# A change to a kernel

A Trainium2 kernel in Tile for eight cores. Each change is traced through the code before it is run; then its result is given, and at the end why.

## The inputs

From the reference program:

~~~python
kernel_name = 'mk_audio_tower_d1_tok_audfeat512_r4_6cce78'
~~~

The reference program's inputs, by name, type and shape, before any split over the cores:

~~~text
x: bfloat16 [64, 750, 128]
L0_tok_W: bfloat16 [128, 2048]
L0_tok_b: bfloat16 [128]
L0_attn_gamma: bfloat16 [128]
L0_attn_beta: bfloat16 [128]
L0_attn_wq1: bfloat16 [512, 128]
L0_attn_wqd: bfloat16 [512, 3]
L0_attn_wk1: bfloat16 [512, 128]
L0_attn_wkd: bfloat16 [512, 3]
L0_attn_wv1: bfloat16 [512, 128]
L0_attn_wvd: bfloat16 [512, 3]
L0_attn_wout: bfloat16 [128, 512]
L0_ffn_gate_weight: bfloat16 [16, 128]
L0_ffn_w1: bfloat16 [16, 512, 128]
L0_ffn_w2: bfloat16 [16, 128, 512]
~~~

## The kernel

This version passes the check below.

~~~python
import concourse.bass as bass
from concourse import mybir
ALU = mybir.AluOpType
ACTF = mybir.ActivationFunctionType
AX = mybir.AxisListType
BF = mybir.dt.bfloat16
F32 = mybir.dt.float32
I32 = mybir.dt.int32
U16 = mybir.dt.uint16
U32 = mybir.dt.uint32
H16 = mybir.dt.float16
AXES = ("core_a", "core_b", "hbm")
NB = 8
N = 93
G = 2
GT = 4 * N
TT = 124
NT = 6
E = 16
XW = 832
NEG = -3.0e38
def input_shard_spec():
    return {
        "x": (AXES, None, None),
        "L0_ffn_w1": (AXES, None, None),
        "L0_ffn_w2": (AXES, None, None),
    }
def bc(ap, axis, n):
    a = ap.unsqueeze(axis)
    shape = list(a.shape)
    shape[axis] = n
    return a.to_broadcast(shape)
def kernel(tc, ins, outs):
    nc = tc.nc
    x, out = ins["x"], outs[0]
    with tc.sbuf_pool(name="const", bufs=1) as C, tc.sbuf_pool(name="work", bufs=1) as S, \
            tc.psum_pool(name="ps", bufs=1) as PP:
        serial = [0]
        rot = {"A": [4, 5], "S": [0, 1, 2, 3], "O": [6, 7]}
        turn = {"A": 0, "S": 0, "O": 0}
        def bank(b, shape, dt, name):
            serial[0] += 1
            return PP.tile(shape, dt, offset=2048 * b, tag="%s_%d" % (name, serial[0]), name=name)
        def psX(x):
            def alloc(shape, dt, name):
                b = rot[x][turn[x] % len(rot[x])]
                turn[x] += 1
                return bank(b, shape, dt, name)
            return alloc
        psA, psS, psO = psX("A"), psX("S"), psX("O")
        def psB(*banks):
            left = list(banks)
            return lambda shape, dt, name: bank(left.pop(0), shape, dt, name)
        V, A, GP, PE = nc.vector, nc.scalar, nc.gpsimd, nc.tensor
        A.preload_act_table_set("natural_log_exp_and_others")
        order = tc.manual_schedule(engines={mybir.EngineType.PE, mybir.EngineType.DVE, mybir.EngineType.Activation,
                                          mybir.EngineType.Pool})
        order.__enter__()
        Wn = S.tile([128, 2048], BF, name="Wn", tag="Wn")
        xs = S.tile([128, 8, 1024], BF, name="xs", tag="big")
        def xload(q):
            nc.sync.dma_start(
                out=xs[0:93, 2 * q:2 * q + 2, :],
                in_=x[2 * q:2 * q + 2, 0:744, :].rearrange("b (c r) d -> c b (r d)", r=8))
        wd, wn = {}, {}
        for nm in ("q", "k", "v"):
            wd[nm] = S.tile([128, 4, 3], BF, name="w%sd" % nm)
            wn[nm] = S.tile([128, 4, 128], BF, name="w%sn" % nm)
        def wload(nm):
            nc.sync.dma_start(out=wn[nm][:], in_=ins["L0_attn_w%s1" % nm].rearrange("(t p) d -> p t d", p=128))
        def wdload(nm):
            nc.sync.dma_start(out=wd[nm][:], in_=ins["L0_attn_w%sd" % nm].rearrange("(t p) j -> p t j", p=128))
        xload(0)
        nc.sync.dma_start(out=xs[93:94, :, 0:768], in_=x[:, 744:750, :].rearrange("b (o r) d -> o b (r d)", o=1))
        nc.sync.dma_start(out=Wn[:], in_=ins["L0_tok_W"][:, :])
        xload(1)
        wdload("q")
        wdload("k")
        xload(2)
        vecs = S.tile([128, 3], BF, name="vecs")
        for i, nm in enumerate(("L0_tok_b", "L0_attn_gamma", "L0_attn_beta")):
            nc.sync.dma_start(out=vecs[:, i:i + 1], in_=ins[nm].rearrange("(p o) -> p o", o=1))
        xload(3)
        wload("q")
        wload("k")
        wdload("v")
        wload("v")
        w1n = S.tile([128, 2, 4, 128], BF, name="w1n")
        nc.sync.dma_start(out=w1n[:], in_=ins["L0_ffn_w1"].rearrange("e (p q) d -> p e q d", q=4))
        w2n = S.tile([128, 2, 512], BF, name="w2n")
        nc.sync.dma_start(out=w2n[:], in_=ins["L0_ffn_w2"].rearrange("e d f -> d e f"))
        won = S.tile([128, 512], BF, name="won")
        nc.sync.dma_start(out=won[:], in_=ins["L0_attn_wout"][:, :])
        gn = S.tile([16, 128], BF, name="gn")
        nc.sync.dma_start(out=gn[:], in_=ins["L0_ffn_gate_weight"][:, :])
        warm = C.tile([128, 512], BF, name="warm")
        V.memset(warm[:], 0.0)
        ident = C.tile([128, 128], BF, name="ident")
        GP.memset(ident[:], 1.0)
        GP.affine_select(out=ident[:], in_=ident[:], compare_op=ALU.is_equal, fill=0.0, base=0,
                         pattern=[[-1, 128]], channel_multiplier=1)
        iotaj = C.tile([128, N], F32, name="iotaj")
        GP.iota(iotaj[:], [[1, N]], base=0, channel_multiplier=0, allow_small_or_imprecise_dtypes=True)
        onesd = C.tile([128, 128], BF, name="onesd")
        V.memset(onesd[:], 1.0 / 128.0)
        ones = C.tile([128, 128], BF, name="ones")
        V.memset(ones[:], 1.0)
        onesh = C.tile([128, 64], H16, name="onesh")
        V.memset(onesh[:], 1.0)
        eps2 = C.tile([128, 1], F32, name="eps2")
        V.memset(eps2[:], 1e-10)
        mhalf = C.tile([TT, 3], F32, name="mhalf")
        GP.memset(mhalf[:], -0.5)
        pTr = [S.tile([128, GT], H16, name="pT%d" % i) for i in range(8)]
        for t in pTr:
            V.memset(t[:], 0.0)
        vt = [S.tile([128, 4, 512], H16, name="v%d" % g) for g in range(G)]
        identh = C.tile([128, 128], H16, name="identh")
        V.tensor_copy(identh[:], ident[:])
        identI = C.tile([128, 144], F32, name="identI")
        identf = identI[:, 0:128]
        V.tensor_copy(identf, ident[:])
        alib = C.tile([128, 8, N], H16, name="alib")
        for h in range(8):
            V.tensor_scalar_mul(alib[:, h, :], iotaj[:], float(2.0 ** -(h + 1)))
        er = C.tile([128, 4], F32, name="er")
        V.tensor_reduce(out=er[96:128], in_=identI[96:128, 96:112].rearrange("p (c b) -> p c b", b=4), axis=AX.X, op=ALU.add)
        dr = C.tile([32, 4], F32, name="dr")
        V.tensor_reduce(out=dr[:], in_=identI[0:32, 0:16].rearrange("p (c b) -> p b c", b=4), axis=AX.X, op=ALU.add)
        V.tensor_scalar_add(dr[:], dr[:], identI[0:32, 16:17])
        w1all = S.tile([128, 8, 1024], BF, name="w1all")
        w2all = S.tile([128, 8, 1024], BF, name="w2all")
        h2s = S.tile([TT, NT, 128], BF, name="h2s")
        h2all = S.tile([TT, 8, NT * 128], BF, name="h2all")
        rts = S.tile([48, 3 * TT + 4], BF, name="rts")
        rtall = S.tile([48, 8, 3 * TT + 4], BF, name="rtall")
        ysend = S.tile([16, 128], F32, name="ysend")
        yall = S.tile([128, 128], F32, name="yall")
        WT = S.tile([128, 16, 128], BF, name="WT", tag="WT")
        xT = [S.tile([128, 4, 8, 94], BF, name="xT%d" % g, tag="xT%d" % g) for g in range(G)]
        for g in range(G):
            GP.memset(xT[g][:, :, 6:8, 93:94], 0.0)
        xnT = [S.tile([128, 4, N + 2], H16, name="xnT%d" % g) for g in range(G)]
        h0T = [S.tile([128, 4 + GT], F32, name="h0T%d" % g) for g in range(G)]
        OT = {}
        for g in range(G):
            GP.memset(xnT[g][:, :, 0:2], 0.0)
            GP.memset(h0T[g][:, GT:], 0.0)
            for hh in range(4):
                OT[g, hh] = S.tile([128, 4 + GT], H16, name="OT%d%d" % (g, hh))
        cl = C.tile([128, 8, N], H16, name="cl")
        cr = [C.tile([128, 4, N], H16, name="cr%d" % i) for i in range(2)]
        bm = C.tile([128, 8, N], BF, name="bm")
        delta = C.tile([32, 4, N], H16, name="delta")
        vecf = C.tile([128, 3], F32, name="vecf")
        wdf = S.tile([128, 4, 3], F32, name="wdf")
        def warmup(n):
            ps = psA([128, 512], F32, "ps_warm")
            for _ in range(n):
                PE.matmul(ps[:], lhsT=warm[:, 0:128], rhs=warm[:], start=True, stop=True, skip_group_check=True)
        def perm(t):
            return t[:, 0:GT].rearrange("q (i p) -> q p i", i=3)
        def tokens(ap):
            return ap.rearrange("q (p i) -> q p i", i=3)
        Wv = Wn[:].rearrange("e (d p) -> e d p", p=16)
        cpy = {"V": V.tensor_copy, "A": A.copy}
        def wtrans(half, eng):
            ps = psS([128, 8, 128], BF, "ps_W")
            for p in range(8):
                PE.transpose(ps[:, p, :], Wv[:, :, half * 8 + p], ident[:])
            cpy[eng](WT[:, half * 8:half * 8 + 8, :], ps[:])
        def xtrans(b, eng):
            t = xT[b // 4][:, b % 4]
            ps = psS([128, 8, 94], BF, "ps_x")
            for r in range(8):
                k = 94 if r < 6 else 93
                PE.transpose(ps[:, r, 0:k], xs[0:k, b, r * 128:(r + 1) * 128], ident[0:k, 0:k])
            def evac():
                cpy[eng[0]](t[:, 0:6, :], ps[:, 0:6, :])
                cpy[eng[-1]](t[:, 6:8, 0:93], ps[:, 6:8, 0:93])
            return evac
        toks = {}
        def tok(g):
            toks[g] = psO([128, 4, N], F32, "ps_tok")
            for p in range(16):
                o, r = divmod(p, 8)
                PE.matmul(toks[g][:], lhsT=WT[:, p, :], rhs=xT[g][:, :, r, o:o + N], start=(p == 0), stop=(p == 15))
        lnst = {}
        def ln1a(g, later=False):
            psf = toks[g][:].rearrange("p a b -> p (a b)")
            h0b = S.tile([128, GT], BF, name="h0b", bufs=2)
            V.tensor_scalar_add(h0b[:], psf, vecf[:, 0:1])
            A.activation(perm(h0T[g]), tokens(psf), ACTF.Identity, bias=vecf[:, 0:1])
            def mean():
                pm = (psO if g else psA)([128, GT], F32, "ps_mean")
                PE.matmul(pm[:], lhsT=onesd[:], rhs=h0b[:], start=True, stop=True)
                lnst[g] = pm
            return mean if later else mean()
        def ln1b(g):
            pm = lnst[g]
            xc = S.tile([128, GT], F32, name="xc", bufs=2)
            V.tensor_sub(tokens(xc[:]), perm(h0T[g]), tokens(pm[:]))
            sq = S.tile([128, GT], BF, name="sq", bufs=2)
            A.activation(sq[:], xc[:], ACTF.Square)
            pv = (psO if g else psA)([128, GT], F32, "ps_var")
            PE.matmul(pv[:], lhsT=onesd[:], rhs=sq[:], start=True, stop=True)
            lnst[g] = xc, pv
        def ln1c(g):
            xc, pv = lnst[g]
            lnv = S.tile([128, GT], F32, name="lnv", bufs=2)
            A.activation(lnv[:], pv[:], ACTF.Ln, bias=eps2[:], scale=1.0 + 1e-5)
            A.activation(lnv[:], lnv[:], ACTF.Exp, scale=-0.5)
            lnst[g] = xc, lnv
        def ln1d(g):
            xc, lnv = lnst[g]
            V.tensor_mul(xc[:], xc[:], lnv[:])
            V.tensor_scalar(out=xnT[g][:, :, 2:N + 2], in0=xc[:].rearrange("p (b n) -> p b n", b=4),
                            scalar1=vecf[:, 1:2], scalar2=vecf[:, 2:3], op0=ALU.mult, op1=ALU.add)
        wT = {nm: [S.tile([128, 3, 128], H16, name="w%sT%d" % (nm, t)) for t in range(4)] for nm in ("q", "k")}
        wT["v"] = S.tile([128, 3, 512], H16, name="wvT")
        dgs = {}
        dgall = S.tile([128, 12, 3, 128], BF, name="dg", tag="dg")
        def diag(nm):
            for t in range(4):
                dg = dgall[:, 4 * "qkv".index(nm) + t]
                if nm == "q":
                    for j in range(3):
                        V.tensor_scalar(out=dg[:, j, :], in0=ident[:], scalar1=wdf[:, t, j:j + 1], scalar2=None,
                                        op0=ALU.mult)
                else:
                    GP.tensor_tensor(out=dg, in0=bc(ident[:], 1, 3), in1=bc(wd[nm][:, t, :], 2, 128), op=ALU.mult)
                dgs[nm, t] = dg
        def wprep(nm, t, eng, psP):
            ps = psP([128, 3, 128], F32, "ps_w")
            PE.matmul(ps[:], lhsT=wn[nm][:, t, :], rhs=dgs[nm, t], start=True, stop=True)
            return lambda: cpy[eng](wT[nm][:, :, t * 128:(t + 1) * 128] if nm == "v" else wT[nm][t][:], ps[:])
        qT, kT = {}, {}
        def qk(g, t, engs):
            for nm, dst, eng in (("q", qT, engs[0]), ("k", kT, engs[1])):
                ps = psA([128, 4, N], F32, "ps_qk")
                for j in range(3):
                    PE.matmul(ps[:], lhsT=wT[nm][t][:, j, :], rhs=xnT[g][:, :, j:j + N], start=(j == 0), stop=(j == 2))
                d = S.tile([128, 4, N], H16, name="%sT%d%d" % (nm, g, t))
                cpy[eng](d[:], ps[:])
                dst[g, t] = d
        def vproj(g, b, eng, psP=None):
            ps = (psP or psA)([N, 512], F32, "ps_v")
            for j in range(3):
                PE.matmul(ps[:], lhsT=xnT[g][:, b, j:j + N], rhs=wT["v"][:, j, :], start=(j == 0), stop=(j == 2))
            cpy[eng](vt[g][0:N, b, :], ps[:])
        negs = {}
        for g in range(G):
            for hf in range(2):
                negs[g, hf] = S.tile([N, 32], H16, name="negm%d%d" % (g, hf))
                GP.memset(negs[g, hf][:], 0.0)
                GP.memset(negs[g, hf][:, 16:17], 1.0)
        def rowmax(g, hf):
            pss = [psS([N, 512], F32, "ps_s") for _ in range(4)]
            for c in range(4):
                PE.matmul(pss[c][:, 0:GT].rearrange("p (b j) -> p b j", b=4), lhsT=ident[:, 0:N],
                          rhs=bc(bm[:, 4 * hf + c, :], 1, 4), start=True, stop=False, skip_group_check=True)
            for hh in range(2):
                for b in range(4):
                    for par in range(2):
                        pb = 64 * par
                        PE.matmul(pss[2 * hh + par][:, b * N:(b + 1) * N], lhsT=qT[g, 2 * hf + hh][pb:pb + 64, b, :],
                                  rhs=kT[g, 2 * hf + hh][pb:pb + 64, b, :], start=False, stop=(b == 3),
                                  skip_group_check=True)
            for c in range(4):
                V.tensor_reduce(out=negs[g, hf][:, 4 * c:4 * c + 4],
                                in_=pss[c][:, 0:GT].rearrange("p (b j) -> p b j", b=4),
                                axis=AX.X, op=ALU.max, negate=True)
        def rowmaxT(g, hf, psP=None):
            pt = (psP or psA)([32, N], H16, "ps_nm")
            PE.transpose(pt[:], negs[g, hf][:], identh[0:N, 0:N])
            V.tensor_tensor(out=cr[hf][96:128], in0=bc(pt[:], 1, 4), in1=delta[:], op=ALU.mult)
        def scores(g, hf):
            pss = [psS([N, 512], F32, "ps_st") for _ in range(4)]
            for c in range(4):
                PE.matmul(pss[c][:, 0:GT], lhsT=cl[:, 4 * hf + c, :], rhs=cr[hf][:].rearrange("p b j -> p (b j)"),
                          start=True, stop=False, skip_group_check=True)
            for hh in range(2):
                for b in range(4):
                    for par in range(2):
                        pb = 64 * par
                        PE.matmul(pss[2 * hh + par][:, b * N:(b + 1) * N], lhsT=kT[g, 2 * hf + hh][pb:pb + 64, b, :],
                                  rhs=qT[g, 2 * hf + hh][pb:pb + 64, b, :], start=False, stop=(b == 3),
                                  skip_group_check=True)
            for c in range(4):
                A.activation(pTr[4 * hf + c][0:N], pss[c][:, 0:GT], ACTF.Exp)
        def pv(g, hh, psP):
            pu = psP([128, 512], F32, "ps_u")
            po = psP([128, 512], F32, "ps_o")
            for par in range(2):
                pb = 64 * par
                PE.matmul(pu[pb:pb + 64, 0:GT], lhsT=onesh[:, 0:64], rhs=pTr[2 * hh + par][:],
                          start=True, stop=True, skip_group_check=True)
            for b in range(4):
                for par in range(2):
                    pb = 64 * par
                    h = 2 * hh + par
                    PE.matmul(po[pb:pb + 64, b * N:(b + 1) * N], lhsT=vt[g][:, b, h * 64:h * 64 + 64],
                              rhs=pTr[2 * hh + par][:, b * N:(b + 1) * N], start=True, stop=True,
                              skip_group_check=True)
            rec = S.tile([128, GT], F32, name="rec", bufs=3)
            A.activation(rec[:], pu[:, 0:GT], ACTF.Ln)
            A.activation(rec[:], rec[:], ACTF.Exp, scale=-1.0)
            return lambda: V.tensor_mul(perm(OT[g, hh]), tokens(po[:, 0:GT]), tokens(rec[:]))
        iota16 = C.tile([128, E], F32, name="iota16")
        xn2 = {}
        oh = S.tile([TT, 2, NT, E], F32, name="oh")
        M = [S.tile([TT, 3, E + 1], BF, name="M%d" % g) for g in range(G)]
        dl = S.tile([TT, NT], F32, name="dl")
        v8 = S.tile([TT, NT, 8], F32, name="v8")
        i8 = S.tile([TT, NT, 8], U32, name="i8")
        wog = S.tile([128, 4, 144], H16, name="wog")
        wlo = S.tile([128, 4, 16], H16, name="wlo")
        hps, rsts = {}, {}
        def begin(g, b):
            hps[g] = bank(b, [128, 3, 144], F32, "ps_h1")
            for i in range(3):
                PE.matmul(hps[g][:, i, :], lhsT=h0T[g][:, TT * i:TT * i + 128], rhs=identI[:], start=(i == 0), stop=False,
                          skip_group_check=True)
        def accum(g, t):
            for i in range(3):
                w = OT[g, t][:, TT * i:TT * i + 128]
                PE.matmul(hps[g][:, i, :], lhsT=w, rhs=wog[:, t, :], start=False, stop=False, skip_group_check=True)
                PE.matmul(hps[g][:, i, 128:144], lhsT=w, rhs=wlo[:, t, :], start=False, stop=(t == 3), skip_group_check=True)
        def gate(g):
            ks = slice(3 * g, 3 * g + 3)
            for i in range(3):
                V.max(v8[:, 3 * g + i, :], hps[g][0:TT, i, 128:144])
            for i in range(3):
                V.max_index(i8[:, 3 * g + i, :], v8[:, 3 * g + i, :], hps[g][0:TT, i, 128:144])
            V.tensor_tensor(out=oh[:, :, ks, :], in0=bc(bc(iota16[0:TT, :], 1, 3), 1, 2),
                            in1=bc(i8[:, ks, 0:2].rearrange("p k a -> p a k"), 3, E), op=ALU.is_equal)
            V.tensor_tensor(out=M[g][:, :, 1:E + 1], in0=oh[:, 0, ks, :], in1=oh[:, 1, ks, :], op=ALU.add)
        def ln2stats(g):
            st = S.tile([TT, 3, 6], F32, name="st", bufs=2)
            mv = S.tile([TT, 3, 2], F32, name="mv", bufs=2)
            for i in range(3):
                V.bn_stats(st[:, i, :], hps[g][0:TT, i, 0:128])
            return st, mv
        def ln2aggr(g, stmv):
            st, mv = stmv
            for i in range(3):
                V.bn_aggr(mv[:, i, :], st[:, i, :])
            rst = S.tile([TT, 3], F32, name="rst", bufs=2)
            GP.tensor_scalar_add(rst[:], mv[:, :, 1], 1e-5)
            GP.tensor_tensor(out=rst[:], in0=rst[:], in1=mhalf[:], op=ALU.pow)
            rsts[g] = mv, rst
        def ln2a(g):
            mv, rst = rsts[g]
            nmr = S.tile([TT, 3], F32, name="nmr", bufs=2)
            GP.tensor_tensor(out=nmr[:], in0=mv[:, :, 0], in1=rst[:], op=ALU.mult)
            GP.tensor_scalar_mul(nmr[:], nmr[:], -1.0)
            rsts[g] = mv, rst, nmr
        def ln2b(g, onV=False):
            mv, rst, nmr = rsts[g]
            for i in range(3):
                t = S.tile([TT, 128], H16, name="xn2_%d" % (3 * g + i))
                h = hps[g][0:TT, i, 0:128]
                if onV:
                    V.tensor_scalar(out=t[:], in0=h, scalar1=rst[:, i:i + 1], scalar2=nmr[:, i:i + 1], op0=ALU.mult, op1=ALU.add)
                else:
                    A.activation(t[:], h, ACTF.Identity, bias=nmr[:, i:i + 1], scale=rst[:, i:i + 1])
                xn2[3 * g + i] = t
        def ln2(g):
            ln2a(g)
            ln2b(g)
        def route(g):
            ks = slice(3 * g, 3 * g + 3)
            V.tensor_tensor(out=dl[:, ks], in0=v8[:, ks, 0], in1=v8[:, ks, 1], op=ALU.subtract)
            V.tensor_tensor(out=dl[:, ks], in0=dl[:, ks], in1=rsts[g][1][:], op=ALU.mult)
        GP.affine_select(out=bm[:], in_=alib[:], compare_op=ALU.is_ge, fill=NEG, base=0,
                         pattern=[[0, 8], [-1, N]], channel_multiplier=1)
        for t in cr:
            GP.memset(t[:], 0.0)
            GP.affine_select(out=t[:], in_=t[:], compare_op=ALU.is_ge, fill=-60000.0, base=0,
                             pattern=[[0, 4], [1, N]], channel_multiplier=-1)
        diag("k")
        GP.memset(vt[0][:], 0.0)
        diag("v")
        GP.memset(vt[1][:], 0.0)
        xg, win, indB, indS, offs, hot = {}, {}, {}, {}, {}, {}
        CH = ((0, 512), (512, 256))
        why = "a count of experts that end at or before the block, clamped to 0..15; a slot number, 0..744"
        for g in range(G):
            xg[g] = S.tile([128, XW], H16, name="xg%d" % g)
            indB[g] = S.tile([128, 6, E], BF, name="indB%d" % g)
            indS[g] = S.tile([128, 8, E], BF, name="indS%d" % g)
            GP.memset(xg[g][:, 768:XW], 0.0)
        def posmm(g, b):
            pp = bank(b, [128, 68], F32, "ps_pos")
            cum = pp[0:TT, 17:68]
            for k in range(3):
                PE.matmul(pp[:, 0:17], lhsT=ones[0:TT, :], rhs=M[g][:, k, :], start=(k == 0), stop=(k == 2),
                          skip_group_check=True)
            PE.matmul(cum, lhsT=Utri[0:TT, 0:TT], rhs=M[g][:].rearrange("p k e -> p (k e)"), start=False, stop=False,
                      skip_group_check=True)
            for k, q in ((1, 0), (2, 0), (2, 1)):
                PE.matmul(cum[:, 17 * k:17 * k + 17], lhsT=ones[0:TT, 0:TT], rhs=M[g][:, q, :], start=False,
                          stop=(q == 1), skip_group_check=True)
            return pp
        pk = {}
        def pos(g, pp):
            off = S.tile([128, 17], F32, name="off%d" % g)
            V.tensor_tensor_scan(out=off[:], data0=onesf[:], data1=pp[:, 0:17], initial=0.0, op0=ALU.mult, op1=ALU.add)
            offs[g] = off
            ps = S.tile([TT, 3, E], F32, name="pos%d" % g)
            V.tensor_tensor(out=ps[:], in0=pp[0:TT, 17:68].rearrange("p (k e) -> p k e", k=3)[:, :, 1:17],
                            in1=bc(off[0:TT, 0:16], 1, 3), op=ALU.add)
            tmp = S.tile([TT, 2, 3, E], F32, name="tmp%d" % g)
            V.tensor_tensor(out=tmp[:], in0=oh[:, :, 3 * g:3 * g + 3, :], in1=bc(ps[:], 1, 2), op=ALU.mult)
            pk[g] = S.tile([TT, 2, 3], F32, name="pk%d" % g)
            V.tensor_reduce(out=pk[g][:], in_=tmp[:], axis=AX.X, op=ALU.add)
        def blocks(g):
            le = S.tile([1, 11, E], F32, name="le%d" % g)
            V.tensor_tensor(out=le[:], in0=bc(offs[g][0:1, 1:17], 1, 11), in1=bc(blk[0:1, 1:12], 2, E), op=ALU.is_le)
            ebf = S.tile([1, 11], F32, name="ebf%d" % g)
            V.tensor_reduce(out=ebf[:], in_=le[:], axis=AX.X, op=ALU.add)
            eb = S.tile([1, 11], I32, name="eb%d" % g)
            V.tensor_scalar_min(eb[:], ebf[:], 15.0)
            offi = S.tile([1, E], I32, name="offi%d" % g)
            V.tensor_copy(offi[:], offs[g][0:1, 0:16])
            return eb, offi
        def inds(g, X):
            off, end = offs[g][:, 0:16], offs[g][:, 1:17]
            c1 = S.tile([128, 6, E], F32, name="c1", bufs=2)
            X.tensor_tensor(out=c1[:], in0=bc(slt[:], 2, E), in1=bc(off, 1, 6), op=ALU.subtract)
            X.tensor_single_scalar(c1[:], c1[:], 64.0, op=ALU.is_ge)
            c2 = S.tile([128, 6, E], F32, name="c2", bufs=2)
            X.tensor_tensor(out=c2[:], in0=bc(end, 1, 6), in1=bc(slt[:], 2, E), op=ALU.subtract)
            X.tensor_single_scalar(c2[:], c2[:], 0.0, op=ALU.is_gt)
            X.tensor_tensor(out=indB[g][:], in0=c1[:], in1=c2[:], op=ALU.mult)
            c3 = S.tile([128, E], F32, name="c3", bufs=2)
            X.tensor_tensor(out=c3[:], in0=end, in1=off, op=ALU.subtract)
            X.tensor_scalar(out=c3[:], in0=c3[:], scalar1=row64[:, 0:1], scalar2=None, op0=ALU.is_gt)
            X.tensor_tensor(out=indS[g][:], in0=pat[:], in1=bc(c3[:], 1, 8), op=ALU.mult)
        ENG = {"V": mybir.EngineType.DVE, "G": mybir.EngineType.Pool}
        engs = {"V": V, "G": GP}
        def regload(ap, n, top):
            return nc.values_load_multi_w_load_instructions(ap, engines=(ENG[n],), min_val=0, max_val=top,
                                                            skip_runtime_bounds_check_because=why)[1]
        wb = {}
        def weights(g, eb, lo=0, hi=11):
            if not wb:
                wb[0] = wb[1] = S.tile([128, 11, 512], BF, name="wb", tag="dg")
            r = regload(eb[0:1, lo:hi], "G", 15)
            for i in range(lo, hi):
                GP.tensor_copy(wb[g][:, i, :].bitcast(F32), w1f[:, bass.ds(r[i - lo], 1), :].bitcast(F32))
        def windows(g, offi, n, lo, hi):
            r = regload(offi[0:1, lo:hi], n, 744)
            for e in range(lo, hi):
                engs[n].tensor_copy(win[g][:, e, :], xg[g][:, bass.ds(r[e - lo], 64)])
        def onehots(g, c):
            lo, w = CH[c]
            if not hot:
                hot["big"] = S.tile([128, 2, 6, 512], H16, name="onehot", tag="big")
            big = hot["big"][:, (2 * g + c) % 2]
            for k in range(3):
                for a in range(2):
                    V.tensor_scalar(out=big[0:TT, 2 * k + a, 0:w], in0=iotaS[0:TT, lo:lo + w],
                                    scalar1=pk[g][:, a, k:k + 1], scalar2=None, op0=ALU.is_equal)
            hot[g, c] = big
        def gather(g, c, b):
            lo, w = CH[c]
            pg = bank(b, [128, 512], F32, "ps_xg")
            for k in range(3):
                for a in range(2):
                    PE.matmul(pg[:, 0:w], lhsT=xn2[3 * g + k][:], rhs=hot[g, c][0:TT, 2 * k + a, 0:w],
                              start=(k == 0 and a == 0), stop=(k == 2 and a == 1))
            def evac(eng):
                cpy[eng](xg[g][:, lo:lo + w], pg[:, 0:w])
            return evac
        w1f = w1all[:].rearrange("p r (e f) -> p (r e) f", e=2)
        def base(g, P, b):
            ps = bank(b, [128, 2, 512], F32, "ps_h")
            hb = S.tile([128, 2, 512], BF, name="hb", bufs=6)
            for u in range(2):
                for hf in range(2):
                    B = 4 * P + 2 * u + hf
                    PE.matmul(ps[64 * hf:64 * hf + 64, u, :], lhsT=xg[g][:, 64 * B:64 * B + 64],
                              rhs=wb[g][:, max(B - 1, 0), :], start=True, stop=True, skip_group_check=True)
            A.activation(hb[:], ps[:], ACTF.Silu)
            return [(hb[:, u, :], indB[g][:, 2 * P + u, :]) for u in range(2)]
        def starts(g, P, b):
            ps = bank(b, [128, 2, 512], F32, "ps_h")
            hb = S.tile([128, 2, 512], BF, name="hb", bufs=6)
            for u in range(2):
                for hf in range(2):
                    e = 4 * P + 2 * u + hf
                    PE.matmul(ps[64 * hf:64 * hf + 64, u, :], lhsT=win[g][:, e, :], rhs=w1f[:, e, :], start=True, stop=True,
                              skip_group_check=True)
            A.activation(hb[:], ps[:], ACTF.Silu)
            return [(hb[:, u, :], indS[g][:, 2 * P + u, :]) for u in range(2)]
        first = [True]
        def hsum(parts, last=False):
            for u, (hb, ind) in enumerate(parts):
                for q in range(4):
                    PE.matmul(phs[:, q, :], lhsT=hb[:, q * 128:(q + 1) * 128], rhs=ind,
                              start=first[0], stop=(last and u == 1), skip_group_check=True)
                    first[0] = False
        warmup(6)
        e0 = xtrans(0, "V")
        e1 = xtrans(1, "A")
        e0(); e1()
        wtrans(0, "V")
        wtrans(1, "A")
        e2 = xtrans(2, "V")
        e3 = xtrans(3, "VA")
        e2(); e3()
        V.tensor_scalar_mul(wdf[:], wd["q"][:], 0.125)
        V.tensor_copy(vecf[:], vecs[:])
        diag("q")
        tok(0)
        e4 = xtrans(4, "V")
        e5 = xtrans(5, "A")
        ln1a(0)
        e4(); e5()
        e6 = xtrans(6, "V")
        e7 = xtrans(7, "V")
        ln1b(0)
        e6()
        wq = [wprep("q", t, "VA"[t % 2], psO if t < 1 else psS) for t in range(4)]
        e7()
        ln1c(0)
        wq[0](); wq[1]()
        wk = [wprep("k", t, "AV"[t % 2], (psS, psA, psA, psS)[t]) for t in range(3)]
        ln1d(0)
        wq[2](); wq[3]()
        wk[0](); wk[1](); wk[2]()
        wk = wprep("k", 3, "V", psS)
        tok(1)
        wk()
        wins = S.tile([128, G, E, 64], H16, name="win", tag="WT")
        for g in range(G):
            win[g] = wins[:, g]
        for g in range(G):
            GP.memset(M[g][:], 0.0)
            for hh in range(4):
                GP.memset(OT[g, hh][:, GT:], 0.0)
        GP.iota(iota16[:], [[1, E]], base=0, channel_multiplier=0, allow_small_or_imprecise_dtypes=True)
        Utri = C.tile([128, 128], BF, name="Utri")
        GP.affine_select(out=Utri[:], in_=ones[:], compare_op=ALU.is_gt, fill=0.0, base=0,
                         pattern=[[1, 128]], channel_multiplier=-1)
        onesf = C.tile([128, 17], F32, name="onesf")
        GP.memset(onesf[:], 1.0)
        iotaS = C.tile([128, 768], U16, name="iotaS")
        GP.iota(iotaS[:], [[1, 768]], base=0, channel_multiplier=0)
        blk = C.tile([1, 12], F32, name="blk")
        GP.iota(blk[:], [[64, 12]], base=0, channel_multiplier=0, allow_small_or_imprecise_dtypes=True)
        slt = C.tile([128, 6], F32, name="slt")
        GP.iota(slt[:], [[128, 6]], base=0, channel_multiplier=1, allow_small_or_imprecise_dtypes=True)
        row64 = C.tile([128, 1], F32, name="row64")
        pat = C.tile([128, 8, E], F32, name="pat")
        GP.memset(pat[:], 1.0)
        for hf in range(2):
            r = slice(64 * hf, 64 * hf + 64)
            GP.iota(row64[r, :], [[0, 1]], base=0, channel_multiplier=1, allow_small_or_imprecise_dtypes=True)
            GP.affine_select(out=pat[r], in_=pat[r], compare_op=ALU.is_equal, fill=0.0, base=hf,
                             pattern=[[2, 8], [-1, E]], channel_multiplier=0)
        GP.memset(rts[:], 0.0)
        mean = ln1a(1, True)
        qk(0, 0, "VA")
        mean()
        qk(0, 1, "VA")
        ln1b(1)
        pwo = psS([128, 4, 128], BF, "ps_wo")
        for t in range(4):
            PE.transpose(pwo[:, t, :], won[:, t * 128:(t + 1) * 128], ident[:])
        gT = S.tile([128, 16], BF, name="gT")
        pgt = psS([128, 16], BF, "ps_g")
        PE.transpose(pgt[:], gn[:], ident[0:16, 0:16])
        V.tensor_copy(gT[:], pgt[:])
        pgm = psS([128, 16], F32, "ps_gm")
        PE.matmul(pgm[:], lhsT=onesd[:], rhs=gT[:], start=True, stop=True)
        V.tensor_copy(wog[:, :, 0:128], pwo[:])
        wonf = S.tile([128, 512], F32, name="wonf", tag="Wn")
        GP.tensor_copy(wonf[:], won[:])
        V.tensor_tensor(out=identI[:, 128:144], in0=gT[:], in1=pgm[:], op=ALU.subtract)
        V.tensor_copy(delta[:], bc(dr[:], 2, N))
        V.tensor_scalar_mul(cl[0:96], bc(ident[0:96, 0:N], 1, 8), 1024.0)
        ln1c(1)
        ln1d(1)
        rowmax(0, 0)
        wv = [wprep("v", t, "A", psO) for t in range(2)]
        for w in wv:
            w()
        wv = [wprep("v", t, "A", psO) for t in range(2, 4)]
        for w in wv:
            w()
        qk(0, 2, "AA")
        pw = psO([128, 4, 16], F32, "ps_wg")
        for t in range(4):
            PE.matmul(pw[:, t, :], lhsT=wonf[:, t * 128:(t + 1) * 128], rhs=identI[:, 128:144], start=(t == 0), stop=True,
                      skip_group_check=True)
        V.tensor_copy(wog[:, :, 128:144], pw[:])
        V.tensor_tensor(out=wlo[:], in0=pw[:], in1=wog[:, :, 128:144], op=ALU.subtract)
        qk(0, 3, "AA")
        rowmaxT(0, 0)
        for a in range(2):
            V.scalar_tensor_tensor(out=cl[96:128, 4 * a:4 * a + 4, :], in0=alib[96:128, 4 * a:4 * a + 4, :],
                                   scalar=identI[96:128, 112:113], in1=bc(er[96:128], 2, N),
                                   op0=ALU.mult, op1=ALU.add)
        pw1 = psO([128, 8, 128], BF, "ps_w1")
        for e in range(2):
            for q in range(4):
                PE.transpose(pw1[:, e * 4 + q, :], w1n[:, e, q, :], ident[:])
        rowmax(0, 1)
        pw2 = psO([128, 8, 128], BF, "ps_w2")
        w2v = w2n[:].rearrange("d e (p q) -> d e p q", q=4)
        for e in range(2):
            for q in range(4):
                PE.transpose(pw2[:, e * 4 + q, :], w2v[:, e, :, q], ident[:])
        w12 = S.tile([128, 2048], BF, name="w12", tag="xT0")
        w1s, w2s = w12[:, 0:1024], w12[:, 1024:2048]
        A.copy(w1s, pw1[:].rearrange("p a b -> p (a b)"))
        vproj(0, 0, "A")
        vproj(0, 1, "A")
        scores(0, 0)
        V.tensor_copy(w2s, pw2[:].rearrange("p a b -> p (a b)"))
        col = tc.collective(replica_groups=[list(range(8))], sems=6,
                            shared_outs=[w1all[:], w2all[:], h2all[:], rtall[:], yall[:]])
        cc = col.__enter__()
        s1, s2, s3, s4, s5, s6 = cc.sems
        n1 = cc.remote_dma_broadcast_einops(w1all[:], w1s, remote_sem=s1, repeat="R p f -> S p R f")
        n2 = cc.remote_dma_broadcast_einops(w2all[:], w2s, remote_sem=s2, repeat="R p f -> S p R f")
        cc.wait_inc(s1, n1, acquire=[w1all[:]])
        cc.wait_inc(s2, n2, acquire=[w2all[:]])
        rowmaxT(0, 1)
        vproj(0, 2, "V")
        vproj(0, 3, "V")
        qk(1, 0, "VA")
        scores(0, 1)
        o = pv(0, 0, psO)
        qk(1, 1, "VV")
        o()
        rowmax(1, 0)
        o = pv(0, 1, psO)
        qk(1, 2, "AA")
        o()
        qk(1, 3, "AV")
        o = pv(0, 2, psO)
        rowmaxT(1, 0)
        o()
        rowmax(1, 1)
        o = pv(0, 3, psO)
        rot["A"] = [5]
        vproj(1, 0, "A")
        scores(1, 0)
        o()
        rowmaxT(1, 1)
        begin(0, 4)
        for t in range(4):
            accum(0, t)
        vproj(1, 1, "V", psB(6))
        gate(0)
        vproj(1, 2, "A", psB(7))
        vproj(1, 3, "A")
        pp = posmm(0, 5)
        o = pv(1, 0, psB(6, 7))
        scores(1, 1)
        pos(0, pp)
        o()
        eb0, offi0 = blocks(0)
        sm = ln2stats(0)
        ln2aggr(0, sm)
        ln2a(0)
        o1 = pv(1, 1, psB(6, 7))
        begin(1, 3)
        accum(1, 0)
        o2 = pv(1, 2, psB(0, 1))
        onehots(0, 0)
        o1()
        weights(0, eb0)
        accum(1, 1)
        o3 = pv(1, 3, psB(6, 7))
        ln2b(0, True)
        o2()
        ev = gather(0, 0, 5)
        accum(1, 2)
        onehots(0, 1)
        o3()
        ev("A")
        accum(1, 3)
        A.preload_act_table_set("silu_and_others")
        ev = gather(0, 1, 2)
        ev("A")
        windows(0, offi0, "G", 0, 16)
        gate(1)
        V.tensor_copy(h2s[:, 0:3, :], hps[0][0:TT, :, 0:128])
        pp = posmm(1, 7)
        pb = [base(0, 0, 0)]
        sm = ln2stats(1)
        pos(1, pp)
        pb.append(base(0, 1, 4))
        ln2aggr(1, sm)
        ln2a(1)
        eb1, offi1 = blocks(1)
        pb.append(base(0, 2, 0))
        weights(1, eb1, 0, 11)
        onehots(1, 0)
        pb.append(starts(0, 0, 4))
        ln2b(1)
        inds(0, V)
        pb.append(starts(0, 1, 0))
        A.copy(h2s[:, 3:6, :], hps[1][0:TT, :, 0:128])
        phs = bank(6, [128, 4, E], F32, "ps_hs")
        ev = gather(1, 0, 2)
        ev("V")
        pb.append(starts(0, 2, 4))
        hsum(pb.pop(0))
        onehots(1, 1)
        n3 = cc.remote_dma_broadcast_einops(h2all[:], h2s[:].rearrange("p a b -> p (a b)"), remote_sem=s3,
                                            repeat="R p f -> S p R f")
        cc.wait_inc(s3, n3, acquire=[h2all[:]])
        hsum(pb.pop(0))
        hsum(pb.pop(0))
        pb.append(starts(0, 3, 0))
        ev = gather(1, 1, 7)
        ev("V")
        hsum(pb.pop(0))
        hsum(pb.pop(0))
        route(0)
        route(1)
        windows(1, offi1, "G", 0, 16)
        inds(1, V)
        sele = C.tile([128, 48], F32, name="sele")
        V.memset(sele[:], 0.0)
        for c in range(2):
            V.tensor_reduce(out=sele[:, 32 * c:32 * c + 16], in_=identf.rearrange("p (r e) -> p e r", r=8),
                            axis=AX.X, op=ALU.add)
        rw = S.tile([TT, 2, NT], F32, name="rw")
        th = S.tile([TT, NT], F32, name="th")
        R = S.tile([TT, NT, E], BF, name="R")
        r1 = S.tile([TT, 2, NT, E], F32, name="r1")
        A.activation(th[:], dl[:], ACTF.Tanh, scale=0.5)
        hs = S.tile([128, 4, E], BF, name="hs")
        w2f = w2all[:].rearrange("p r (e q d) -> p (r e) q d", e=2, q=4)
        py = None
        def hcopy(P):
            V.tensor_copy(hs[:, :, 4 * P:4 * P + 4], phs[:, :, 4 * P:4 * P + 4])
        def ypart(P):
            for e in range(4 * P, 4 * P + 4):
                for q in range(4):
                    PE.matmul(py[:, e:e + 1], lhsT=w2f[:, e, q, :], rhs=hs[:, q, e:e + 1], start=(q == 0), stop=(q == 3),
                              skip_group_check=True)
        seq = [(base, 0), (base, 1), (base, 2), (starts, 0), (starts, 1), (starts, 2), (starts, 3)]
        for n, (f, P) in enumerate(seq):
            pb.append(f(1, P, (2, 4, 0)[n % 3]))
            hsum(pb.pop(0))
            if n == 0:
                pcnt = bank(7, [48, 1], F32, "ps_cnt")
                for hf in range(2):
                    for g in range(G):
                        for k in range(3):
                            PE.matmul(pcnt[32 * hf:32 * hf + 16], lhsT=M[g][:, k, 1:17], rhs=ones[0:TT, 0:1],
                                      start=(g == 0 and k == 0), stop=(g == 1 and k == 2), skip_group_check=True)
                for hf in range(2):
                    V.tensor_copy(rts[32 * hf:32 * hf + 16, 3 * TT:3 * TT + 2].bitcast(F32), pcnt[32 * hf:32 * hf + 16])
            if n == 1:
                V.tensor_scalar(out=rw[:, 0, :], in0=th[:], scalar1=0.5, scalar2=0.5, op0=ALU.mult, op1=ALU.add)
                V.tensor_scalar(out=rw[:, 1, :], in0=th[:], scalar1=-0.5, scalar2=0.5, op0=ALU.mult, op1=ALU.add)
                V.tensor_tensor(out=r1[:], in0=oh[:], in1=bc(rw[:], 3, E), op=ALU.mult)
                V.tensor_tensor(out=R[:], in0=r1[:, 0], in1=r1[:, 1], op=ALU.add)
            if n == 3:
                pr = bank(7, [48, 3, TT], BF, "ps_rt")
                for k in range(NT):
                    g, i = divmod(k, 3)
                    PE.transpose(pr[32 * g:32 * g + 16, i, :], R[:, k, :], ident[0:TT, 0:TT])
                for g in range(2):
                    V.tensor_copy(rts[32 * g:32 * g + 16, 0:3 * TT], pr[32 * g:32 * g + 16].rearrange("p k t -> p (k t)"))
                n4 = cc.remote_dma_broadcast_einops(rtall[:], rts[:], remote_sem=s4, repeat="R p f -> S p R f")
                cc.wait_inc(s4, n4, acquire=[rtall[:]])
            if n == 5:
                py = bank(7, [128, E], F32, "ps_y")
                hcopy(0)
        hcopy(1)
        ypart(0)
        hsum(pb.pop(0))
        hcopy(2)
        ypart(1)
        hsum(pb.pop(0), last=True)
        hcopy(3)
        ypart(2)
        ypart(3)
        ysb = S.tile([128, E], F32, name="ysb")
        V.tensor_copy(ysb[:], py[:])
        pyt = bank(6, [16, 128], F32, "ps_yt")
        PE.transpose(pyt[:], ysb[:], identf)
        V.tensor_copy(ysend[:], pyt[:])
        n5 = cc.remote_dma_broadcast_einops(yall[:], ysend[:], remote_sem=s5, repeat="R p f -> S (R p) f")
        cc.wait_inc(s5, n5, acquire=[yall[:]])
        col.__exit__(None, None, None)
        cnt = S.tile([48, 1], F32, name="cnt")
        V.memset(cnt[:], 1.0)
        for c in range(2):
            r = slice(32 * c, 32 * c + 16)
            V.tensor_reduce(out=cnt[r], in_=rtall[r, :, 3 * TT:3 * TT + 2].bitcast(F32).rearrange("p r o -> p o r"),
                            axis=AX.X, op=ALU.add)
        V.tensor_scalar_max(cnt[:], cnt[:], 1.0)
        V.reciprocal(cnt[:], cnt[:])
        fbank = [0, 1, 2, 3, 4]
        def prefill(r):
            ps = bank(fbank[r % 5], [TT, 3, 128], F32, "ps_f0")
            PE.matmul(ps[:].rearrange("p a b -> p (a b)"), lhsT=ident[0:TT, 0:TT],
                      rhs=h2all[:, r, 0:384], start=True, stop=False, skip_group_check=True)
            return ps
        pre = {r: prefill(r) for r in range(5)}
        pym = bank(5, [48, 128], F32, "ps_ym")
        PE.matmul(pym[:], lhsT=sele[:], rhs=yall[:], start=True, stop=True)
        ym = S.tile([48, 128], BF, name="ym")
        V.tensor_scalar_mul(ym[:], pym[:], cnt[:, 0:1])
        ov = out.rearrange("(r g b) n d -> r g (b n) d", r=8, g=2)
        osb8 = S.tile([TT, 8, 2, 384], BF, name="osb", tag="big")
        for r in range(8):
            p0 = pre[r]
            p1 = bank((6, 7, 5)[r % 3], [TT, 3, 128], F32, "ps_f1")
            for i in range(3):
                PE.matmul(p0[:, i, :], lhsT=rtall[0:16, r, i * TT:(i + 1) * TT], rhs=ym[0:16, :], start=False,
                          stop=(i == 2), skip_group_check=True)
                PE.matmul(p1[:, i, :], lhsT=rtall[32:48, r, i * TT:(i + 1) * TT], rhs=ym[32:48, :], start=(i == 0),
                          stop=(i == 2), skip_group_check=True)
            osb = osb8[:, r]
            A.copy(osb[:, 0, :], p0[:].rearrange("p a b -> p (a b)"))
            V.tensor_tensor(out=osb[:, 1, :], in0=p1[:].rearrange("p a b -> p (a b)"), in1=h2all[:, r, 384:768],
                            op=ALU.add)
            if r == 0:
                for g in range(2):
                    nc.sync.dma_start(out=ov[r, g].rearrange("(p i) d -> p (i d)", i=3), in_=osb[:, g, :])
            else:
                nc.sync.dma_start(out=ov[r].rearrange("g (p i) d -> p g (i d)", i=3), in_=osb)
            if 2 <= r < 5:
                pre[r + 3] = prefill(r + 3)
        order.__exit__(None, None, None)
~~~

## The check

Each version is built for the chip and then run in the instruction-level simulator with its race detector on. The run must end, and the outputs must be finite and agree with the reference within bounds. A version can fail by a data race, a semaphore race, a deadlock, NaN or inf, wrong values, a read of memory that it has not written, or a refusal by the build. The simulator fills memory that was never written with NaN and refuses most reads of bytes that still belong to an earlier tile. Tile gives a tile its slot at its first write; tiles of one tag take their slots in the order in which the code first writes them, while other ready work may be reordered; a deadlock over slots is found when the kernel is built.

## Change 1, to the kernel above

~~~diff
--- before.py
+++ after.py
@@ -414,15 +414,15 @@
             V.tensor_tensor(out=tmp[:], in0=oh[:, :, 3 * g:3 * g + 3, :], in1=bc(ps[:], 1, 2), op=ALU.mult)
             pk[g] = S.tile([TT, 2, 3], F32, name="pk%d" % g)
             V.tensor_reduce(out=pk[g][:], in_=tmp[:], axis=AX.X, op=ALU.add)
-        def blocks(g):
+        def blocks(g, X=V):
             le = S.tile([1, 11, E], F32, name="le%d" % g)
-            V.tensor_tensor(out=le[:], in0=bc(offs[g][0:1, 1:17], 1, 11), in1=bc(blk[0:1, 1:12], 2, E), op=ALU.is_le)
+            X.tensor_tensor(out=le[:], in0=bc(offs[g][0:1, 1:17], 1, 11), in1=bc(blk[0:1, 1:12], 2, E), op=ALU.is_le)
             ebf = S.tile([1, 11], F32, name="ebf%d" % g)
-            V.tensor_reduce(out=ebf[:], in_=le[:], axis=AX.X, op=ALU.add)
+            X.tensor_reduce(out=ebf[:], in_=le[:], axis=AX.X, op=ALU.add)
             eb = S.tile([1, 11], I32, name="eb%d" % g)
-            V.tensor_scalar_min(eb[:], ebf[:], 15.0)
+            X.tensor_scalar_min(eb[:], ebf[:], 15.0)
             offi = S.tile([1, E], I32, name="offi%d" % g)
-            V.tensor_copy(offi[:], offs[g][0:1, 0:16])
+            X.tensor_copy(offi[:], offs[g][0:1, 0:16])
             return eb, offi
         def inds(g, X):
             off, end = offs[g][:, 0:16], offs[g][:, 1:17]
@@ -654,34 +654,34 @@
         begin(0, 4)
         for t in range(4):
             accum(0, t)
-        vproj(1, 1, "V", psB(6))
+        scores(1, 1)
         gate(0)
+        vproj(1, 1, "A", psB(6))
+        pp = posmm(0, 0)
         vproj(1, 2, "A", psB(7))
+        begin(1, 3)
         vproj(1, 3, "A")
-        pp = posmm(0, 5)
-        o = pv(1, 0, psB(6, 7))
-        scores(1, 1)
         pos(0, pp)
-        o()
-        eb0, offi0 = blocks(0)
+        eb0, offi0 = blocks(0, GP)
         sm = ln2stats(0)
         ln2aggr(0, sm)
         ln2a(0)
-        o1 = pv(1, 1, psB(6, 7))
-        begin(1, 3)
+        o0 = pv(1, 0, psB(6, 7))
+        o1 = pv(1, 1, psB(0, 1))
+        o0()
+        onehots(0, 0)
         accum(1, 0)
-        o2 = pv(1, 2, psB(0, 1))
-        onehots(0, 0)
+        o2 = pv(1, 2, psB(6, 7))
         o1()
         weights(0, eb0)
+        ln2b(0, True)
         accum(1, 1)
-        o3 = pv(1, 3, psB(6, 7))
-        ln2b(0, True)
+        o3 = pv(1, 3, psB(0, 1))
         o2()
         ev = gather(0, 0, 5)
         accum(1, 2)
+        o3()
         onehots(0, 1)
-        o3()
         ev("A")
         accum(1, 3)
         A.preload_act_table_set("silu_and_others")
~~~

### Trace

1. Diff, in order.
 - `blocks` gains `X=V`. Four operations on `le0`, `ebf0`, `eb0`, `offi0` (SBUF, one partition) may move to another engine.
 - `scores(1, 1)` moves ahead of `gate(0)`: banks 0 to 3, `pTr[4..7]`, `cr[1]`.
 - `vproj(1, 1)` evacuates on A instead of V: bank 6.
 - `posmm(0, 5)` becomes `posmm(0, 0)`. `begin(1, 3)` moves up, before `vproj(1, 3)`.
 - `blocks(0, GP)`.
 - `pv(1, 0)` stays in 6,7 but moves later. `pv(1, 1)` takes 0,1, `pv(1, 2)` takes 6,7, `pv(1, 3)` takes 0,1.
 - `onehots(0, 0)`, `ln2b(0, True)` and `o3()` change places; tags `big` and `rec`.

2. Does `scores(1, 1)` have its inputs so early? It reads `cl`, `cr[1]`, `kT[1, 2]`, `kT[1, 3]`, `qT[1, 2]`, `qT[1, 3]`. `rowmaxT(1, 1)` writes `cr[1][96:128]` just before `begin(0, 4)`, and `qk(1, 3)` is far above. Its outputs are `pTr[4 * hf + c]`, so 4 to 7. The old readers of these are `pv(0, 2)` (4,5) and `pv(0, 3)` (6,7), both issued on PE before it. Tile adds the write-after-read waits. `pv(1, 0)` reads `pTr[0]` and `pTr[1]`, from `scores(1, 0)`; no overlap. Banks 0 to 3 held the `ps_st` tiles of `scores(1, 0)`, whose four Exps are earlier on A. Inputs and space are there.

3. Is there a cycle of PE, A and V here? PE order: `begin(0, 4)`, `accum(0, 0..3)`, scores, `vproj(1, 1)`, `posmm`, `vproj(1, 2)`, `begin(1, 3)`, `vproj(1, 3)`. `accum(0, 3)` needs `OT[0, 3]`, written by the `o()` that stands before `rowmaxT(1, 1)` on V. `posmm` needs `M[0]` from `gate(0)`, which needs only bank 4, finished earlier on PE. A runs four Exps, then the three vproj copies, each behind PE work printed earlier. Every wait points backwards in the text.

4. Banks under the early part. Bank 6 for `vproj(1, 1)` and bank 7 for `vproj(1, 2)` held `ps_u` and `ps_o` of `pv(0, 3)`; its Ln and its `o()` come earlier. Bank 0 for `ps_pos` held a score tile read by an Exp issued before. Bank 3 for `hps[1]`: likewise. Bank 5 for `vproj(1, 3)` held `ps_nm` of `rowmaxT(1, 1)`, read by V already. Each new tile has an earlier last reader that it waits for.

5. Do the written-bits survive the moves? `posmm` opens with `start=(k == 0)` on `pp[:, 0:17]`, over 128 partitions. The Trainium skill's PSUM page says this clears the whole 2 KiB bank over the written quadrants, so `cum` with `start=False` overwrites first and then adds. In bank 0 no other group opens until `pv(1, 1)`, which waits for `pos` to finish reading. `begin(1, 3)` starts with `start=(i == 0)` over all 128 rows of bank 3, and nothing else opens a group in bank 3 until the accumulation ends: `gather(0, 1, 2)` is bank 2, `base(0, 0, 0)` banks 0 and 1. The sums are intact.

6. The pv chain by hand.
 - `pv(1, 0)`: `ps_u` bank 6, `ps_o` bank 7, after the A copies of `vproj(1, 1)` and `vproj(1, 2)`. It also reads `vt[1]` for b = 0..3; `vproj(1, 3)` is printed before it.
 - `pv(1, 1)`: bank 0 after `pos(0, pp)`, whose scan and addition are the last readers of `pp`; bank 1 after an Exp.
 - `pv(1, 2)`: banks 6,7, after `o0()`, issued on V above.
 - `pv(1, 3)`: banks 0,1, after `o1()`, issued above.
 `rec` has three buffers: writes 1 and 2 are outstanding, `o0()` releases 1, write 3 follows, `o1()` releases 2, write 4 follows. At most two are live before each write. No slot wait points forward.

7. Does PE wait for V while V waits for PE? V: `pos`, `ln2stats`, `bn_aggr`, `o0`, `onehots(0, 0)`, `o1`, `ln2b`, `o2`, `o3`, `onehots(0, 1)`. PE: `pv(1, 0)`, `pv(1, 1)`, `accum(1, 0)` (needs `o0`), `pv(1, 2)`, `accum(1, 1)` (needs `o1`), `pv(1, 3)`, `gather(0, 0)`, `accum(1, 2)` (needs `o2`), `accum(1, 3)` (needs `o3`). `o1` needs only `pv(1, 1)`; `o3` only `pv(1, 3)`. `ln2b` needs `rst` and `nmr` from Pool, which there need `mv` from V, already issued. `onehots(0, 1)` precedes `gather(0, 1, 2)`. The order is acyclic.

8. Later banks. `base(0, 0, 0)` takes 0,1, last used by `pv(1, 3)`, drained by A and `o3()`. `posmm(1, 7)` takes 7, freed by `o2()`. `base(0, 1, 4)` takes 4,5: `hps[0]` is last read by the V copy into `h2s`, bank 5 by `ev("A")`. `phs` in 6 follows `pv(1, 2)`. All printed earlier.

9. `blocks(0, GP)`: operand placement. `offs[0]`, `blk`, `le0`, `ebf0`, `eb0` and `offi0` are all in SBUF, so the ban on Pool in PSUM is not touched. `blk` is written by `GP.iota`, `offs[0]` by V in `pos`. Broadcast inputs on Pool already occur in `diag`. All sits in partition 0, one Q7 core's share, and Tile orders the chain and the register load of `eb[0:1, lo:hi]`. Values are counts up to 16 and offsets up to 744, exact in fp32; the I32 outputs only convert them.

10. Are `is_le` and `tensor_reduce` along X legal on Pool? The Trainium skill's GPSIMD page measures `tensor_reduce` along the partition axis and recommends VectorE for the free dimension, without forbidding the other. No other line of the kernel reduces on `GP`. No printed line refuses it; this remains the one open legality question, with output in fp32 so no low-precision check arises.

11. `vproj(1, 1, "A")` is `A.copy` from PSUM fp32 to H16 in SBUF, the form of its neighbours. `big` is first written in `onehots(0, 0)`, after every `xtrans` read of `xs`; `dg` goes to `wb` after all wprep reads. Both closed.

12. Weighing: banks, slots and queue orders all close. The riskiest access is `pv(1, 1)` over `pp` in bank 0, closed by `pos(0, pp)` standing before it; the remaining doubt is the Pool reduction, which could be refused at build. The forecast is a pass.

Verdict before the run: it passes the check (chance of passing: 70 in 100).

### Result

The version was refused by the build.

~~~text
AssertionError: tensor_tensor on nc.gpsimd: is_le with in0 dt.float32, in1 dt.float32 and out dt.float32 has no Pool-engine datapath: with a floating-point out the Pool engine runs only pow, or add, subtract and mult on floating-point inputs (neuron-cc: NCC_IBIR766 "the Pool engine only supports pow/add/subtract/mult for float TensorTensor", or NCC_IXCG966 / NCC_IXCG083 when in0 is a 32- or 64-bit integer); use nc.vector.tensor_tensor
~~~

## Trying a fix

The message refuses a `tensor_tensor` on `nc.gpsimd` whose op is `is_le` and whose `in0`, `in1` and `out` are all float32. `blocks(0, GP)` binds `X` to Pool, so its first operation compares the fp32 ends `offs[0]` with the fp32 `blk` into the fp32 `le0`. With a floating-point output Pool runs only pow, add, subtract and mult there. The line set off by the change is the `X.tensor_tensor` in `blocks`; step 10 left its legality open. A repair has to supply the comparison on an engine that has it. The message names the vector engine, and `offs[0]` is written there anyway, so only this line returns to `V`; the other three operations stay on `X`. The other `GP.tensor_tensor` lines use only mult and pow, and `inds` is called with `V`.

~~~diff
--- before.py
+++ after.py
@@ -417,5 +417,5 @@
         def blocks(g, X=V):
             le = S.tile([1, 11, E], F32, name="le%d" % g)
-            X.tensor_tensor(out=le[:], in0=bc(offs[g][0:1, 1:17], 1, 11), in1=bc(blk[0:1, 1:12], 2, E), op=ALU.is_le)
+            V.tensor_tensor(out=le[:], in0=bc(offs[g][0:1, 1:17], 1, 11), in1=bc(blk[0:1, 1:12], 2, E), op=ALU.is_le)
             ebf = S.tile([1, 11], F32, name="ebf%d" % g)
             X.tensor_reduce(out=ebf[:], in_=le[:], axis=AX.X, op=ALU.add)
~~~

The refused comparison becomes the form that the passing kernel already used, and Tile orders the Pool reduction after it. No bytes, banks or slots are added, and V issues the comparison after `pos(0, pp)`, so no wait points forward. What the first refusal may have hidden is the next line: a Pool `tensor_reduce` along X, which no other line uses, and then the Pool minimum with I32 output. That reduction carries most of the remaining risk. Chance of passing: 62 in 100.

The patched version was refused by the build.

~~~text
AssertionError: assertion failed: (engine == EngineType::DVE &&
matches!(axis, AxisListType::X | AxisListType::XY | AxisListType::XYZ |
AxisListType::XYZW)) ||
(engine == EngineType::Pool &&
matches!(axis, AxisListType::C | AxisListType::XYZWC))
~~~

### A second try, on top of the first

The first fault is gone and another one that it hid now shows: the build no longer names `is_le`, and stops at an assertion on engine and axis. The assertion lets DVE reduce along X, XY, XYZ or XYZW, and Pool only along C or XYZWC. The message names no line, but `X.tensor_reduce` in `blocks` is the only reduction that can reach Pool: `blocks(0, GP)` asks it to sum the 16 experts of `le0` with `axis=AX.X`. Step 10 asked about this and left it open. The sum runs along the free dimension within one partition, so an axis that Pool accepts would compute something else. A repair can supply the X reduction on the vector engine, beside the comparison that feeds it. The minimum and the copy stay on `X`, and all other printed reductions already stand on `V`.

~~~diff
--- before.py
+++ after.py
@@ -419,5 +419,5 @@
             V.tensor_tensor(out=le[:], in0=bc(offs[g][0:1, 1:17], 1, 11), in1=bc(blk[0:1, 1:12], 2, E), op=ALU.is_le)
             ebf = S.tile([1, 11], F32, name="ebf%d" % g)
-            X.tensor_reduce(out=ebf[:], in_=le[:], axis=AX.X, op=ALU.add)
+            V.tensor_reduce(out=ebf[:], in_=le[:], axis=AX.X, op=ALU.add)
             eb = S.tile([1, 11], I32, name="eb%d" % g)
             X.tensor_scalar_min(eb[:], ebf[:], 15.0)
~~~

DVE with X is a pair that the assertion accepts, and the unmodified kernel used this very line. Pool still makes `eb0` and `offi0` from values complete on V, and its register load follows them. The new risk is a third refusal, of the Pool minimum or copy with fp32 input and I32 output; neither pairing occurs elsewhere on `GP`. The bank and slot orders remain acyclic, so a pass is likelier than not. Chance of passing: 80 in 100.

The patched version passed the check.

The run confirms that the comparison and the X reduction were the only operations of `blocks(0, GP)` that the build refused; it was not run on a chip. The patch cures the fault. It gives up two of the four operations meant for Pool, while the minimum, the copy and the whole reordering stay.

## Why change 1 failed

Two rules decide the case, both from the build's messages. A Pool `tensor_tensor` with a floating-point output has no comparison. A Pool `tensor_reduce` takes only an axis that includes the partitions, C or XYZWC, so `axis=AX.X` belongs to the Vector engine. Before the change `blocks` had no engine parameter, and both lines were written with `V`, which protected them. The build stopped at the first refusal and so hid the second.

On a chip. The build refuses this version, so no program exists and nothing reaches a chip.

The trace in hindsight. Step 10 went wrong on the comparison. It asked "Are `is_le` and `tensor_reduce` along X legal on Pool?", then weighed only the reduction. The comparison, the first operation that `blocks` issues, got no test of its own, and step 12 carried forward only "the Pool reduction" as a possible refusal. That doubt was sound: the first try's run shows that the reduction is refused too. Yet "No printed line refuses it" was no ground for a forecast of a pass.

The printed code held a hint. Every `GP.tensor_tensor` in the kernel before the change uses `mult` or `pow`: `diag`, the rst power in `ln2aggr`, and the product in `ln2a`. The comparing `tensor_tensor` calls, in `gate` and in `blocks`, are on `V`, as is every `tensor_reduce`, and `inds(g, X)`, which also takes an engine, is called only as `inds(0, V)` and `inds(1, V)`. That pattern suggests both limits without proving them.

Step 9's finding that the operands are in SBUF is correct but does not settle whether an operation exists on the engine. The conclusions of steps 3 to 8 on banks, slots and queue order agree with the patched version, which keeps those moves and passed.

To carry over. When a change moves a helper from the Vector engine to Pool, check every operation in turn, with its ALU op, dtypes and axis: a Pool `tensor_tensor` with a floating-point output takes only pow, or add, subtract and mult on floating-point inputs, so `is_le` is refused, and a Pool `tensor_reduce` takes only axis C or XYZWC, so X is refused. The first refusal can hide the next.
